# A change to a kernel

A Trainium2 kernel in raw Bass. Each change is traced through the code before it is run; then its result is given, and at the end why.

## The inputs

The reference program's inputs, by name, type and shape:

~~~text
x: float32 [8, 128, 128]
ctx_1024: float32 [8, 128, 128]
L0_attn_in_proj_w: float32 [512, 128]
L0_attn_conv_w: float32 [256, 1, 4]
L0_attn_conv_bias: float32 [256]
L0_attn_x_proj_w: float32 [40, 256]
L0_attn_dt_proj_w: float32 [256, 8]
L0_attn_dt_proj_bias: float32 [256]
L0_attn_A_log: float32 [256, 16]
L0_attn_D_skip: float32 [256]
L0_attn_convb_w: float32 [256, 1, 4]
L0_attn_convb_bias: float32 [256]
L0_attn_x_proj_b_w: float32 [40, 256]
L0_attn_dt_proj_b_w: float32 [256, 8]
L0_attn_dt_proj_b_bias: float32 [256]
L0_attn_A_b_log: float32 [256, 16]
L0_attn_D_b_skip: float32 [256]
L0_attn_out_proj_w: float32 [128, 256]
L0_xattn_Wq: float32 [128, 128]
L0_xattn_Wk: float32 [128, 128]
L0_xattn_Wv: float32 [128, 128]
L0_xattn_Wo: float32 [128, 128]
L0_ffn_gate_w: float32 [128, 8]
L0_ffn_w1: float32 [8, 128, 512]
L0_ffn_w2: float32 [8, 512, 128]
~~~

## The kernel

This version passes the check below. Parts that the changes do not touch are left out, as marked.

~~~python
from contextlib import ExitStack
import concourse.bass as bass
from concourse import mybir
F32 = mybir.dt.float32
BF16 = mybir.dt.bfloat16
U32 = mybir.dt.uint32
ALU = mybir.AluOpType
ACT = mybir.ActivationFunctionType
AX = mybir.AxisListType
P = 128
BANK = 512
EPS = 1e-5
def decoder_layer_kernel(nc, x, ctx_1024, in_proj_w, conv_w, conv_bias, x_proj_w, dt_proj_w, dt_proj_bias,
                         A_log, D_skip, convb_w, convb_bias, x_proj_b_w, dt_proj_b_w, dt_proj_b_bias,
                         A_b_log, D_b_skip, out_proj_w, Wq, Wk, Wv, Wo, gate_w, w1, w2, out):
    B, S, D = x.shape
    T = B * S
    TH = T // 2
    HB = B // 2
    DI = in_proj_w.shape[0] // 2
    NH = DI // P
    N = A_log.shape[1]
    R = dt_proj_w.shape[1]
    K = conv_w.shape[2]
    PAD = K - 1
    SP = S + 2 * PAD
    B3, C0, DT0 = 3 * N, 64, 96
    XM = DT0 + R
    VB = 6
    HEADS = 16
    DH = D // HEADS
    GH = 4
    CH = 8
    LAST = 2 * B + 6
    ROUTE0 = 2 * B + 3
    E = gate_w.shape[1]
    F = w1.shape[2]
    FC = F // P
    CAP = 160
    HC = CAP // 2
    SLOTS = E * CAP
    ST = SLOTS // P
    SCALE = float(DH) ** -0.5
    assert S == P and D == P and TH == BANK and NH == 2 and CH * S == 2 * BANK
    d_slots = nc.dram_tensor("dispatched_tokens", (SLOTS + T, D), F32).ap()
    d_expert = nc.dram_tensor("expert_outputs", (SLOTS + P, D), F32).ap()
    with ExitStack() as ctx:
        def sb(name, shape, dt=F32):
            return ctx.enter_context(nc.sbuf_tensor(name, shape, dt))
        def sem(name):
            return ctx.enter_context(nc.semaphore(name))
        bank = ctx.enter_context(nc.psum_tensor("bank", [P, 8, BANK], F32))
# ... lines 53 to 90 left out
        du = uT
        arena = sb("arena", [P, 12, T])
        head_mask = sb("head_mask", [P, GH])
        k_maskT = sb("k_maskT", [P, B, GH, S])
        k_flat = k_maskT[:, :, :, :].rearrange("p b j k -> p (b j k)")
        v_pad = delta[:, :, :, :].rearrange("p a h t -> p (a h t)").rearrange("p (b h e) -> p b h e", b=B, h=HEADS)
        x1 = x_tok
        x2 = ctx_tok
        stats = sb("stats", [P, B, 6])
        moments = sb("moments", [P, B, 2])
        rstd = sb("rstd", [P, B])
        neg_half = sb("neg_half", [P, B])
        soft_buf = k_flat.rearrange("p (c t) -> p c t", t=T)
        soft = [[(soft_buf[:, 2 * h, :], soft_buf[:, 2 * h + 1, :], arena[:, 8 + h, :]) for h in range(NH)],
                [(soft_buf[:, 2 * h, :], soft_buf[:, 2 * h + 1, :], soft_buf[:, 2 * h, :]) for h in range(NH)]]
        rmax = sb("rmax", [P, 2, CH])
        rsum = sb("rsum", [P, 2, CH])
        route = sb("route", [P, 3, B, E])
        route_b = sb("route_b", [P, 8, B])
        zeros = sb("zeros", [P, D])
        tri = sb("tri", [P, P], BF16)
        ones = sb("ones", [P, P], BF16)
        route_mask_bf = sb("route_mask_bf", [P, B, E], BF16)
        rev_e = sb("rev_e", [P, B, E])
        dump = sb("dump", [P, B])
        slot_u = sb("slot_u", [P, B], U32)
        take_u = sb("take_u", [P, B], U32)
        wk = arena[:, 8, :].rearrange("p (a k d) -> p a k d", a=2, k=K)
        u_pre = delta[:, 1, :, :]
        xi = k_flat[:, 0:NH * B * SP].rearrange("p (h b s) -> p h b s", h=NH, b=B)
        ctxT = arena[:, 10, :]
        dA = [[arena[:, 2 * (g % 2) + h, :] for h in range(NH)] for g in range(2)]
        dBx = [[arena[:, 4 + 2 * (g % 2) + h, :] for h in range(NH)] for g in range(2)]
        hs = [[arena[:, 8 + 2 * (g % 2) + h, :] for h in range(NH)] for g in range(2)]
        wo_pad = arena[:, 11, 0:BANK].rearrange("p (h e) -> p h e", h=HEADS)
        rests = soft_t[0:2 * N, :]
        y_rest = arena[:, 0, 0:BANK]
        yzT = uT[:, 0, :, :]
        res1 = arena[:, 8, :].rearrange("p (b d) -> p b d", b=B)
        x1T = arena[:, 9, :]
        qT = arena[:, 10, :]
        prob = [arena[:, c, :].rearrange("p (h k) -> p h k", h=CH) for c in range(3)]
        probT = [arena[:, 3 + c, :].rearrange("p (h k) -> p h k", h=CH) for c in range(2)]
        outT = [arena[:, 6, BANK * c:BANK * c + BANK] for c in range(2)]
        res2 = arena[:, 8, :].rearrange("p (b d) -> p b d", b=B)
        x2T = arena[:, 9, :]
        xe = arena[:, 0:2, :].rearrange("p a t -> p (a t)")[:, 0:SLOTS].rearrange("p (j d) -> p j d", j=ST)
        xeT = arena[:, 2:4, :].rearrange("p a t -> p (a t)")[:, 0:SLOTS]
        eoT = [arena[:, 9, CAP * k:CAP * k + CAP] for k in range(2)]
        hid = [arena[:, 4 + e, 0:FC * CAP].rearrange("p (c s) -> p c s", c=FC) for e in range(2)]
        eo = arena[:, 6:8, :].rearrange("p a (e s d) -> p (a e) s d", s=2, d=D)
        back = arena[:, 10, :].rearrange("p (b d) -> p b d", b=B)
        res3 = arena[:, 8, :].rearrange("p (b d) -> p b d", b=B)
        y_out = arena[:, 11, :].rearrange("p (b d) -> p b d", b=B)
        mamba_in = [(conv_w, conv_bias, x_proj_w, dt_proj_w, dt_proj_bias, A_log, D_skip),
                    (convb_w, convb_bias, x_proj_b_w, dt_proj_b_w, dt_proj_b_bias, A_b_log, D_b_skip)]
        def col(vec, h):
            return vec_cols[:, NH * vec + h:NH * vec + h + 1]
        x_in, win_in, small_in, wout_in = sem("x_in"), sem("win_in"), sem("small_in"), sem("wout_in")
        conv_w_in, small_gp_in = sem("conv_w_in"), sem("small_gp_in")
        ctx_in, attn_w_in, moe_w_in = sem("ctx_in"), sem("attn_w_in"), sem("moe_w_in")
        full = [sem(f"bank{i}_full") for i in range(8)]
        read = [sem(f"bank{i}_read") for i in range(8)]
        dve, act, pool = sem("dve_steps"), sem("act_steps"), sem("pool_steps")
        ident_ok, consts_ok, dtw_ok, pads_ok = sem("ident_ok"), sem("consts_ok"), sem("dtw_ok"), sem("pads_ok")
        wk_ok, diag_ok, sel_ok, head_mask_ok = sem("wk_ok"), sem("diag_ok"), sem("sel_ok"), sem("head_mask_ok")
        dt_rows_ok, parts_ok, a_exp, a_ok = sem("dt_rows_ok"), sem("parts_ok"), sem("a_exp"), sem("a_ok")
        rest_added = sem("rest_added")
        xpad_ok, conv_ok, silu_ok, e_used = sem("xproj_pad_ok"), sem("conv_ok"), sem("silu_ok"), sem("e_used")
        soft_in, delta_ok, du_ok = sem("softplus_terms"), sem("delta_ok"), sem("du_ok")
        b_bc, b_sb = sem("b_broadcast"), sem("b_in_sbuf")
        u_used = sem("u_used")
        dA_ok, dBx_ok, scanned = sem("dA_ok"), sem("dBx_ok"), sem("scanned")
        turned, acc_ok, part_ok, added = sem("turned"), sem("acc_ok"), sem("y_part_ok"), sem("added")
        var_ok, rstd_ok, x1_ok, x2_ok = sem("var_ok"), sem("rstd_ok"), sem("x1_ok"), sem("x2_ok")
        exp_ok, sums_ok, prob_ok = sem("exp_ok"), sem("sums_ok"), sem("prob_ok")
        av_half = sem("av_half")
        wo_pad_ok, v_zero = sem("wo_pad_ok"), sem("v_zero")
        gate_d, gate_exp, route_mask = sem("gate_shifted"), sem("gate_exp"), sem("route_mask")
        slots_ok, zero_ok, dispatched = sem("slots_ok"), sem("zero_ok"), sem("dispatched")
        xe_in = [sem(f"xe_in{k}") for k in range(2)]
        take_ok, eo_out, y_ok, stored = sem("take_ok"), sem("eo_out"), sem("y_ok"), sem("stored")
        gathered = [sem(f"gathered_pair{k}") for k in range(B // 2)]
        plan = [("xT0", 0), ("xT1", 1), ("winT", 2), ("wkT0", 3)]
        plan += [(f"xi{h}{th}", 2 * h + th) for h in range(NH) for th in range(2)]
        plan += [("u0_0", 4), ("u0_1", 5), ("xproj", 6), ("dtw", 7), ("wkT1", 0), ("woutT", 1), ("qkv", 2), ("woT", 4)]
        plan += [("z00", 3), ("z01", 6), ("z10", 7), ("z11", 0), ("x0_0", 2), ("x0_1", 3), ("c0", 7)]
        plan += [(f"d0{h}{th}", 2 * h + th) for h in range(NH) for th in range(2)]
        plan += [("skip0_0", 7), ("skip0_1", 4), ("skip0_2", 5), ("y_rest", 6), ("u1_0", 2), ("u1_1", 3)]
        scan_from = len(plan)
        plan += [("x1_0", 7), ("x1_1", 7), ("c1", 7)]
        plan += [(f"d1{h}{th}", 7) for h in range(NH) for th in range(2)]
        plan += [("skip1_0", 7), ("skip1_1", 7), ("skip1_2", 7)]
        plan += [(f"yT{h}{th}", 2 * th + h) for th in range(2) for h in range(NH)]
        plan += [("ctxT0", 6), ("ctxT1", 7)]
        plan += [("o0", 4), ("o1", 5), ("k0", 0), ("v0", 1), ("k1", 2), ("v1", 3)]
        plan += [("x1T0", 6), ("q0", 4), ("x1T1", 7), ("s0", 0, 2), ("q1", 5), ("s1", 2, 2)]
        for i in range(LAST):
            if 1 <= i < 2 * B - 1:
                plan += [(f"s{i + 1}", 2 * ((i + 1) % 2), 2)]
            if 2 <= i < 2 * B + 2:
                plan += [(f"pT{i - 2}", 4, 2)]
            if i % 2 == 0 and 4 <= i < 2 * B + 4:
                plan += [(f"av{i // 2 - 2}", 6)]
            if i % 2 == 1 and 5 <= i < 2 * B + 5:
                plan += [(f"wo{i // 2 - 2}", 7)]
            if i == ROUTE0:
                plan += [("x2T0", 0), ("logits0", 1)]
        plan += [("count0", 2), ("x2T1", 3), ("logits1", 4), ("count1", 5)]
        plan += [("xeT0", 0), ("xeT1", 1), ("xeT2", 2)]
        for e in range(E + 2):
            plan += [(f"h{e}", 2 * (e % 2), 2)] if e < E else []
            plan += [(f"eoT{e - 1}", 4 + (e - 1) % 2)] if 1 <= e <= E else []
            plan += [(f"eo{e - 2}", 6 + e % 2)] if e >= 2 else []
        where, before, holder, uses = {}, {}, [None] * 8, [0] * 8
        for n, (name, i, *width) in enumerate(plan):
            if n == scan_from:
                held_at_scan, holder = holder[0:6], [None] * 6 + holder[6:8]
            banks = range(i, i + (width or [1])[0])
            where[name] = (i, uses[i])
            before[name] = sorted({holder[k] for k in banks} - {None})
            uses[i] += 1
            for k in banks:
                holder[k] = name
        def wait_read(eng, name):
            i, n = where[name]
            eng.wait_ge(read[i], n + 1)
        def to_fill(pe, name):
            for old in before[name]:
                wait_read(pe, old)
            return bank[:, where[name][0], :]
        def filled(name, last):
            last.then_inc(full[where[name][0]], 1)
        def to_read(eng, name):
            i, n = where[name]
            eng.wait_ge(full[i], n + 1)
            return bank[:, i, :]
        def was_read(name, last):
            last.then_inc(read[where[name][0]], 1)
        ROWS_AT, C_AT, D_AT, SKIP_AT = (0, 1), 3, (4, 5, 6, 7), (8, 9, 10)
        EXP_AT, REST_AT, ADD_AT, LN_AT, DELTA_AT, DU_AT = (7, 9), (8, 10), (10, 12), 12, (13, 14), (14, 15)
        def half(th):
            return slice(TH * th, TH * th + TH)
        def group(g):
            return slice(HB * g, HB * g + HB)
        def tiles(ap, n):
            return ap.rearrange("p (a c) -> p a c", a=n)
        block = ctx.enter_context(nc.Block())
        @block.sync
        def _(sp):
            sp.dma_start(x_tok[:, :, :], x.rearrange("b s d -> s b d")).then_inc(x_in, 16)
            sp.dma_start(win, in_proj_w.rearrange("(c p) d -> p c d", p=P)).then_inc(win_in, 16)
            for dr in range(2):
                sp.dma_start(cw[:, dr, :, :],
                             mamba_in[dr][0].rearrange("(h p) a k -> p h (a k)", p=P)).then_inc(conv_w_in, 16)
            for dr in range(2):
                _, cb, xp, _, dtb, _, dsk = mamba_in[dr]
                for v, vec in ((dr, cb), (2 + dr, dtb), (4 + dr, dsk)):
                    sp.dma_start(vec_rows[NH * v:NH * v + NH, :],
                                 vec.rearrange("(h p) -> h p", p=P)).then_inc(small_in, 16)
                sp.dma_start(xproj[:, dr, :], xp).then_inc(small_in, 16)
            sp.dma_start(wout, out_proj_w).then_inc(wout_in, 16)
            for n, w in enumerate((Wq, Wk, Wv, Wo)):
                sp.dma_start(wqkvo[:, n, :], w).then_inc(attn_w_in, 16)
            sp.dma_start(ctx_tok[:, :, :], ctx_1024.rearrange("b s d -> s b d")).then_inc(ctx_in, 16)
            sp.dma_start(gate[:, :], gate_w).then_inc(moe_w_in, 16)
            sp.dma_start(w1_sb[:, :, :], w1.rearrange("e d f -> d e f")).then_inc(moe_w_in, 16)
            sp.dma_start(w2_sb[:, :, :, :], w2.rearrange("e (c p) d -> p e c d", p=P)).then_inc(moe_w_in, 16)
            sp.wait_ge(consts_ok, 1)
            sp.dma_start(d_slots[0:SLOTS, :].rearrange("(j p) d -> p j d", p=P),
                         zeros[:, :].unsqueeze(1).to_broadcast([P, ST, D])).then_inc(zero_ok, 16)
            sp.dma_start(d_expert[SLOTS:SLOTS + P, :], zeros[:, :]).then_inc(zero_ok, 16)
            sp.wait_ge(dispatched, 16 * B)
            d_xe = d_slots[0:SLOTS, :].rearrange("(j p) d -> p j d", p=P)
            sp.dma_start(xe[:, 0:4, :], d_xe[:, 0:4, :]).then_inc(xe_in[0], 16)
            sp.dma_start(xe[:, 4:ST, :], d_xe[:, 4:ST, :]).then_inc(xe_in[1], 16)
            d_eo = d_expert[0:SLOTS, :].rearrange("(e s p) d -> p e s d", e=E, s=2)
            for e in range(0, E, 2):
                wait_read(sp, f"eo{e}")
                wait_read(sp, f"eo{e + 1}")
                sp.dma_start(d_eo[:, e:e + 2, :, :], eo[0:HC, e:e + 2, :, :]).then_inc(eo_out, 16)
            for g in range(2):
                sp.wait_ge(y_ok, HB * (g + 1))
                sp.dma_start(out[HB * g:HB * g + HB].rearrange("b s d -> s b d"),
                             y_out[:, group(g), :]).then_inc(stored, 16)
            sp.wait_ge(stored, 32)
        @block.gpsimd
        def _(gp):
            steps = [0]
            def link(ins):
                steps[0] += 1
                ins.then_inc(pool, 1)
                gp.wait_ge(pool, steps[0])
            link(gp.memset(ident[:, :], 0.0))
            gp.affine_select(out=ident[:, :], in_=ident[:, :], compare_op=ALU.not_equal, fill=1.0, base=0,
                             pattern=[[-1, P]], channel_multiplier=1).then_inc(ident_ok, 1)
            for dr in range(2):
                gp.dma_start(dtw[:, dr, :, DT0:XM],
                             mamba_in[dr][3].rearrange("(h p) r -> p h r", p=P)).then_inc(small_gp_in, 16)
                gp.dma_start(a_log[:, dr, :, :],
                             mamba_in[dr][5].rearrange("(h p) n -> p h n", p=P)).then_inc(small_gp_in, 16)
            gp.memset(xT[:, :, 0:PAD], 0.0).then_inc(pads_ok, 1)
            gp.memset(xT[:, :, PAD + S:SP], 0.0).then_inc(pads_ok, 1)
            gp.memset(dtw[:, :, :, 0:DT0], 0.0).then_inc(dtw_ok, 1)
            gp.memset(xi[:, :, :, 0:PAD], 0.0).then_inc(pads_ok, 1)
            gp.memset(xi[:, :, :, PAD + S:SP], 0.0).then_inc(pads_ok, 1)
            gp.memset(xprojT[:, :, :, :], 0.0).then_inc(xpad_ok, 1)
            link(gp.memset(wo_pad, 0.0))
            gp.wait_ge(attn_w_in, 64)
            gp.tensor_copy(wo_pad[:, :, 0:DH], wqkvo[:, 3, :].rearrange("p (h e) -> p h e", h=HEADS)).then_inc(wo_pad_ok, 1)
            gp.memset(zeros[:, :], 0.0).then_inc(consts_ok, 1)
            gp.memset(neg_half[:, :], -0.5).then_inc(consts_ok, 1)
            gp.memset(ones[:, :], 1.0).then_inc(consts_ok, 1)
            link(gp.memset(tri[:, :], 1.0))
            gp.affine_select(out=tri[:, :], in_=tri[:, :], compare_op=ALU.is_ge, fill=0.0, base=0,
                             pattern=[[1, P]], channel_multiplier=-1).then_inc(consts_ok, 1)
            gp.iota(rev_e[:, :, :], pattern=[[0, B], [-1, E]], base=E, channel_multiplier=0,
                    allow_small_or_imprecise_dtypes=True).then_inc(consts_ok, 1)
            gp.iota(dump[:, :], pattern=[[S, B]], base=SLOTS, channel_multiplier=1,
                    allow_small_or_imprecise_dtypes=True).then_inc(consts_ok, 1)
            def dbx_step(g, slot, dr, restarts=False):
                gp.wait_ge(b_sb, g + 1)
                for h in range(NH):
                    if isinstance(g, int) and g == 0:
                        gp.wait_ge(du_ok, h + 1)
                    if not isinstance(g, int) or g >= 2:
                        gp.wait_ge(scanned, NH * (g - 2) + h + 1)
                    if restarts:
                        edge = (S - 1) * dr
                        link(gp.memset(tiles(dA[slot][h], B)[:, :, edge:edge + 1], 0.0))
                    gp.tensor_tensor(dBx[slot][h], du[:, dr, h, :], b_row[:, slot, :], ALU.mult).then_inc(dBx_ok, 1)
            for g in range(N):
                dbx_step(g, g % 2, 0, restarts=g < 2)
                if g in ADD_AT:
                    h = ADD_AT.index(g)
                    gp.wait_ge(e_used, NH + h + 1)
                    relu = soft[1][h][1]
                    gp.tensor_tensor(relu, relu, soft_t[:, :], ALU.add).then_inc(rest_added, 1)
                if g in DELTA_AT:
                    h = DELTA_AT.index(g)
                    _, relu, ln = soft[1][h]
                    gp.wait_ge(soft_in, 3 * NH + h + 1)
# ... lines 333 to 340 left out
            def rstd_of(norm, g):
                gp.wait_ge(var_ok, B * norm + HB * g + HB)
                link(gp.tensor_scalar(rstd[:, group(g)], moments[:, group(g), 1], EPS, None, ALU.add))
                gp.tensor_tensor(rstd[:, group(g)], rstd[:, group(g)], neg_half[:, group(g)],
                                 ALU.pow).then_inc(rstd_ok, 1)
            def rstds(norm):
                for g in range(2):
                    rstd_of(norm, g)
# ... lines 349 to 365 left out
                gp.indirect_dma_start(back[:, b, :], None, d_expert,
                                      bass.IndirectOffsetOnAxis(take_u[:, b:b + 1], 0)).then_inc(gathered[b // 2], 16)
            rstds(2)
        @block.scalar
        def _(sc):
            def evacuate(name, dst, rearranged=lambda ap: ap, func=ACT.Copy, **how):
                was_read(name, sc.activation(dst, rearranged(to_read(sc, name)), func, **how))
            evacuate("xT1", xT[:, group(1), PAD:PAD + S], lambda ap: tiles(ap, HB))
            evacuate("winT", winT[:, :, :], lambda ap: tiles(ap, 2 * NH))
            evacuate("wkT0", wkT[:, 0, :, :], lambda ap: tiles(ap, K))
            for h in (1, 0):
                for th in range(2):
                    evacuate(f"xi{h}{th}", xi[:, h, group(th), PAD:PAD + S], lambda ap: tiles(ap, HB))
            evacuate("dtw", dtT[DT0:XM, :, :, :].rearrange("p a h e -> p (a h) e"),
                     lambda ap: tiles(ap, 2 * NH)[DT0:XM, :, :])
            def silu_u(dr):
                for th in range(2):
                    evacuate(f"u{dr}_{th}", uT[:, dr, 0, half(th)], func=ACT.Silu, bias=col(dr, 0))
                sc.wait_ge(conv_ok, dr + 1)
                sc.activation(uT[:, dr, 1, :], u_pre[:, dr, :], ACT.Silu, bias=col(dr, 1)).then_inc(silu_ok, 1)
            wait_read(sc, "xproj")
            silu_u(0)
            evacuate("qkv", qkvT[:, :, :], lambda ap: tiles(ap[:, 0:3 * D], 3))
            evacuate("woT", woT[:, :, :], lambda ap: tiles(ap, HEADS // GH))
            for h in range(NH):
                for th in range(2):
                    evacuate(f"z{h}{th}", szT[:, h, half(th)], func=ACT.Silu)
            def copy_rows(dr, th):
                sc.activation(rows[C0:XM, half(th)], to_read(sc, f"x{dr}_{th}")[C0:XM, :],
                              ACT.Copy).then_inc(dt_rows_ok, 1)
            def copy_c(dr):
                evacuate(f"c{dr}", c_col[:, dr, :, :], lambda ap: tiles(ap[:, 0:B * N], B))
            def absolute(dr, h, th):
                sc.activation(soft[dr][h][0][:, half(th)], to_read(sc, f"d{dr}{h}{th}"), ACT.Abs,
                              bias=col(2 + dr, h)).then_inc(act, 1)
            def exp_abs(dr, h):
                e = soft[dr][h][0]
                sc.wait_ge(act, 2 * NH * dr + 2 * h + 2)
                sc.activation(e, e, ACT.Exp, scale=-1.0).then_inc(soft_in, 1)
            def log_one_plus(dr, h):
                e, _, ln = soft[dr][h]
                sc.wait_ge(soft_in, 2 * NH * dr + NH)
                if dr:
                    sc.wait_ge(e_used, NH * dr + h + 1)
                sc.activation(ln, e, ACT.Ln, bias=1.0).then_inc(soft_in, 1)
            for th in range(2):
                copy_rows(0, th)
            copy_c(0)
            sc.wait_ge(conv_ok, 2)
            for h in range(NH):
                for th in range(2):
                    absolute(0, h, th)
            sc.wait_ge(small_gp_in, 16 * 4)
            sc.activation(a_neg[:, :, :, :], a_log[:, :, :, :], ACT.Exp).then_inc(a_exp, 1)
            for h in range(NH):
                exp_abs(0, h)
            for h in range(NH):
                log_one_plus(0, h)
            def y_parts(g, n, slot, dr):
                sc.wait_ge(turned, 4 * g + 4)
                if not isinstance(g, int) or g >= 2:
                    sc.wait_ge(added, g - 1)
                for b in range(VB, B):
                    at = DI * (b - VB)
                    last = sc.activation(y_part[:, slot, at:at + DI], bank[:, 5, at:at + DI], ACT.Copy,
                                         scale=c_col[:, dr, b, bass.ds(n, 1)])
                last.then_inc(part_ok, 1)
            def scan_step(g, n, slot, dr):
                sc.wait_ge(b_bc, g + 1)
                if not isinstance(g, int) or g >= 2:
                    sc.wait_ge(dBx_ok, NH * (g - 1))
                sc.activation(b_row[:, slot, :], bank[:, 0:2, :].rearrange("p a t -> p (a t)"),
                              ACT.Copy).then_inc(b_sb, 1)
                inner = slice(1 - dr, S - dr)
                for h in range(NH):
                    if isinstance(g, int) and g == 0:
                        sc.wait_ge(delta_ok, h + 1)
                    if not isinstance(g, int) or g >= 2:
                        sc.wait_ge(scanned, NH * (g - 2) + h + 1)
                    sc.activation(tiles(dA[slot][h], B)[:, :, inner], tiles(delta[:, dr, h, :], B)[:, :, inner],
                                  ACT.Exp, scale=a_neg[:, dr, h, bass.ds(n, 1)]).then_inc(dA_ok, 1)
            sc.wait_ge(a_ok, 1)
            wait_read(sc, "c0")
            for g in range(N):
                scan_step(g, g, g % 2, 0)
                if g == 1:
                    silu_u(1)
                if g >= 2:
                    y_parts(g - 2, g - 2, g % 2, 0)
                if g - 2 in ROWS_AT:
                    copy_rows(1, g - 2)
                if g - 2 == C_AT:
                    copy_c(1)
                if g - 2 in D_AT:
                    h, th = D_AT.index(g - 2) // 2, D_AT.index(g - 2) % 2
                    absolute(1, h, th)
                    evacuate(f"d1{h}{th}", soft[1][h][1][:, half(th)], func=ACT.Relu, bias=col(3, h))
                if g in EXP_AT:
                    exp_abs(1, EXP_AT.index(g))
                if g == LN_AT:
                    for h in range(NH):
                        log_one_plus(1, h)
            sc.wait_ge(delta_ok, 2 * NH)
            for j in range(2):
                scan_step(N + j, j, j, 1)
                y_parts(N + j - 2, N + j - 2, j, 0)
            with sc.Fori(1, N // 2, 1) as i:
                for j in range(2):
                    scan_step(N + 2 * i + j, 2 * i + j, j, 1)
                    y_parts(N + 2 * i + j - 2, 2 * i + j - 2, j, 1)
            for j in range(2):
                y_parts(2 * N - 2 + j, N - 2 + j, j, 1)
            evacuate("y_rest", y_rest)
            for g in range(2):
                evacuate(f"ctxT{g}", ctxT[:, half(g)])
            for g in range(2):
                sc.wait_ge(head_mask_ok, 1)
                src = tiles(to_read(sc, f"k{g}"), HB)
                for j in range(GH):
                    last = sc.activation(k_maskT[:, group(g), j, :], src, ACT.Copy, scale=head_mask[:, j:j + 1])
                was_read(f"k{g}", last)
                evacuate(f"v{g}", v_pad[:, group(g), :, 0:DH].rearrange("p b h e -> p (b h) e"),
                         lambda ap: tiles(ap, HB * HEADS))
            evacuate("x1T1", x1T[:, half(1)])
            evacuate("q1", qT[:, half(1)])
            def route_exp(g):
                sc.wait_ge(gate_d, g + 1)
                sc.activation(route[:, 1, group(g), :], route[:, 0, group(g), :], ACT.Exp).then_inc(gate_exp, 1)
            for i in range(LAST):
                if i < 2 * B:
                    wait_read(sc, f"s{i}")
                    sc.activation(prob[i % 3], prob[i % 3], ACT.Exp, scale=SCALE).then_inc(exp_ok, 1)
                if 2 <= i < 2 * B + 2:
                    c = i - 2
                    to_read(sc, f"pT{c}")
                    if c >= 2:
                        if c % 2:
                            to_read(sc, f"av{c // 2 - 1}")
                        else:
                            sc.wait_ge(av_half, c // 2)
                    was_read(f"pT{c}", sc.activation(probT[c % 2].rearrange("p h k -> p (h k)"),
                                                     bank[:, 4:6, :].rearrange("p a t -> p (a t)"), ACT.Copy))
                if i % 2 == 0 and 4 <= i < 2 * B + 4:
                    b = i // 2 - 2
                    if b >= 2:
                        to_read(sc, f"wo{b - 2}")
                    evacuate(f"av{b}", outT[b % 2])
                if i == ROUTE0 + 1:
                    route_exp(0)
            evacuate("x2T1", x2T[:, half(1)])
            route_exp(1)
            evacuate("xeT0", xeT[:, 0:BANK])
            evacuate("xeT2", xeT[:, 2 * BANK:SLOTS], lambda ap: ap[:, 0:SLOTS - 2 * BANK])
            for e in range(E):
                to_read(sc, f"h{e}")
                if e >= 2:
                    to_read(sc, f"eoT{e - 2}")
                i = where[f"h{e}"][0]
                was_read(f"h{e}", sc.activation(
                    hid[e % 2], bank[:, i:i + 2, :].rearrange("p a (c s) -> p (a c) s", c=2)[:, :, 0:CAP], ACT.Relu))
        @block.tensor
        def _(pe):
            def turn(dst, src):
                return pe.transpose(dst, src, ident[0:src.shape[0], 0:src.shape[0]])
            def turn_group(name, sources):
                dst = to_fill(pe, name)
                for n, src in enumerate(sources):
                    last = turn(dst[0:src.shape[1], src.shape[0] * n:src.shape[0] * (n + 1)], src)
                filled(name, last)
            pe.wait_ge(ident_ok, 1)
            pe.wait_ge(x_in, 16)
            for g in range(2):
                turn_group(f"xT{g}", [x_tok[:, b, :] for b in range(HB * g, HB * g + HB)])
            pe.wait_ge(win_in, 16)
            turn_group("winT", [win[:, c, :] for c in range(2 * NH)])
            pe.wait_ge(wk_ok, K)
            turn_group("wkT0", [wk[:, 0, k, :] for k in range(K)])
            pe.wait_ge(pads_ok, 4)
            for g in range(2):
                wait_read(pe, f"xT{g}")
            wait_read(pe, "winT")
            def project_in(name, c, th):
                dst = to_fill(pe, name)
                filled(name, pe.matmul(dst, winT[:, c, :], xT[:, group(th), PAD:PAD + S], start=True, stop=True))
# ... lines 550 to 552 left out
            def conv(dr):
                wait_read(pe, f"wkT{dr}")
                for th in range(2):
                    dst = to_fill(pe, f"u{dr}_{th}")
                    for k in range(K):
                        off = k if dr == 0 else 2 * PAD - k
                        last = pe.matmul(dst, wkT[:, dr, k, :], xT[:, group(th), off:off + S],
                                         start=(k == 0), stop=(k == K - 1))
                    filled(f"u{dr}_{th}", last)
# ... lines 562 to 564 left out
            RX = R + 2 * N
# ... lines 566 to 582 left out
            def project_rows(dr, th):
                wait_read(pe, f"u{dr}_{th}")
                pe.wait_ge(silu_ok, dr + 1)
                dst = to_fill(pe, f"x{dr}_{th}")
                for h in range(NH):
                    last = pe.matmul(dst[0:XM, :], xprojT[:, dr, h, :], uT[:, dr, h, half(th)],
                                     start=(h == 0), stop=(h == NH - 1))
                filled(f"x{dr}_{th}", last)
            def turn_c(dr):
                pe.wait_ge(dt_rows_ok, 2 * dr + 2)
                dst = to_fill(pe, f"c{dr}")
                for b in range(B):
                    last = pe.transpose(dst[:, N * b:N * b + N], rows[C0:C0 + N, S * b:S * b + S],
                                        ident[C0:C0 + N, C0:C0 + N])
                filled(f"c{dr}", last)
            def project_delta(dr, h, th):
                pe.wait_ge(dt_rows_ok, 2 * dr + th + 1)
                dst = to_fill(pe, f"d{dr}{h}{th}")
                filled(f"d{dr}{h}{th}", pe.matmul(dst, dtT[DT0:XM, dr, h, :], rows[DT0:XM, half(th)],
                                                  start=True, stop=True))
# ... lines 603 to 627 left out
            def to_all(dr, n, done):
                for th in range(2):
                    last = pe.matmul(bank[:, th, :], sel[:, bass.ds(n, 1), :].rearrange("p a m -> p (a m)"),
                                     parts[:, dr, half(th)], start=True, stop=True)
                last.then_inc(done, 1)
            def add_part(g, slot):
                pe.wait_ge(part_ok, g + 1)
                return pe.matmul(bank[:, 6, :], ident[:, :], y_part[:, slot, :], start=False, stop=False,
                                 skip_group_check=True)
# ... lines 637 to 668 left out
            for g in range(N):
                if g == N - 2:
                    pe.wait_ge(parts_ok, 2)
                scan_step(g, g % 2, (0, g + 2) if g < N - 2 else (1, g + 2 - N))
                if g in ROWS_AT:
                    project_rows(1, ROWS_AT.index(g))
                if g == C_AT:
                    turn_c(1)
                if g in D_AT:
                    project_delta(1, D_AT.index(g) // 2, D_AT.index(g) % 2)
                if g in SKIP_AT:
                    pair = SKIP_AT.index(g)
                    skip(1, pair)
                    if pair == VB // 2 - 1:
# ... lines 683 to 715 left out
            def turn_x1(g):
                pe.wait_ge(x1_ok, HB * (g + 1))
                turn_group(f"x1T{g}", [x1[:, b, :] for b in range(HB * g, HB * g + HB)])
            def queries(g):
                wait_read(pe, f"x1T{g}")
                dst = to_fill(pe, f"q{g}")
                filled(f"q{g}", pe.matmul(dst, qkvT[:, 0, :], x1T[:, half(g)], start=True, stop=True))
# ... lines 723 to 732 left out
            def scores(i):
                b, c = i // 2, i % 2
                to_fill(pe, f"s{i}")
                wait_read(pe, f"k{b // HB}")
                wait_read(pe, f"q{b // HB}")
                for g in (2 * c, 2 * c + 1):
                    rows = slice(32 * g, 32 * g + 32)
                    last = pe.matmul(bank[:, g, :], qT[rows, S * b:S * b + S],
                                     k_maskT[rows, b, :, :].rearrange("p j k -> p (j k)"), start=True, stop=True)
                filled(f"s{i}", last)
            def turn_probs(i):
                pe.wait_ge(prob_ok, i + 1)
                to_fill(pe, f"pT{i}")
                for h in range(CH):
                    last = turn(bank[:, 4 + h // 4, S * (h % 4):S * (h % 4) + S], prob[i % 3][:, h, :])
                filled(f"pT{i}", last)
# ... lines 749 to 761 left out
            def gate_logits(g):
                pe.wait_ge(x2_ok, HB * (g + 1))
                turn_group(f"x2T{g}", [x2[:, b, :] for b in range(HB * g, HB * g + HB)])
                pe.wait_ge(moe_w_in, 48)
                dst = to_fill(pe, f"logits{g}")
                wait_read(pe, f"x2T{g}")
                for b in range(HB):
                    t0 = TH * g + S * b
                    last = pe.matmul(dst[:, E * b:E * b + E], x2T[:, t0:t0 + S], gate[:, :], start=True, stop=True)
                filled(f"logits{g}", last)
# ... lines 772 to 840 left out
        def _(ve):
            steps = [0]
            def link(ins):
                steps[0] += 1
                ins.then_inc(dve, 1)
                ve.wait_ge(dve, steps[0])
            def evacuate(name, dst, rearranged=lambda ap: ap):
                was_read(name, ve.tensor_copy(dst, rearranged(to_read(ve, name))))
# ... lines 849 to 856 left out
            def conv(dr):
                pre = tiles(u_pre[:, dr, :], B)
                for k in range(K):
                    off = k if dr == 0 else 2 * PAD - k
                    src, tap = xi[:, 1, :, off:off + S], cw[:, dr, 1, k:k + 1]
                    if k == 0:
                        link(ve.tensor_scalar(pre, src, tap, None, ALU.mult))
                    else:
                        last = ve.scalar_tensor_tensor(pre, src, tap, pre, ALU.mult, ALU.add)
                        if k < K - 1:
                            link(last)
                last.then_inc(conv_ok, 1)
# ... lines 869 to 877 left out
                ve.tensor_copy(xp_j[:, :, N * r:N * r + N], by_j[:, :, R:R + N])
            ve.tensor_copy(xp_j[:, :, C0:C0 + N], by_j[:, :, R + N:R + 2 * N])
            ve.tensor_copy(xp_j[:, :, DT0:XM], by_j[:, :, 0:R])
            was_read("xproj", ve.tensor_copy(vec_cols[:, :], src[:, 256:256 + 6 * NH]))
            evacuate("wkT1", wkT[:, 1, :, :], lambda ap: tiles(ap, K))
            evacuate("woutT", woutT[:, :, :], lambda ap: tiles(ap[:, 0:NH * P], NH))
            wait_read(ve, "xproj")
            for dr in range(2):
                for h in range(NH):
                    last = ve.tensor_scalar(diag_d[:, dr, h, :], ident[:, :], col(4 + dr, h), None, ALU.mult)
            last.then_inc(diag_ok, 1)
            link(ve.tensor_reduce(sel_id[:, :], ident[0:B3, 0:B3].rearrange("p (r n) -> p n r", r=3), AX.X, ALU.add))
            ve.tensor_copy(sel[:, :, :], sel_id[:, :].unsqueeze(2).to_broadcast([B3, N, P])).then_inc(sel_ok, 1)
            ve.tensor_reduce(head_mask[:, :], ident[:, :].rearrange("p (g j i) -> p j g i", g=4, j=GH),
                             AX.XY, ALU.add).then_inc(head_mask_ok, 1)
            conv(1)
            def split_rows(dr, th):
                cols = half(th)
                src = to_read(ve, f"x{dr}_{th}")
                link(ve.tensor_copy(parts[:, dr, cols], src[0:B3, :]))
                ve.wait_ge(dt_rows_ok, 2 * dr + th + 1)
                was_read(f"x{dr}_{th}", ve.tensor_tensor(rests[:, cols], src[0:2 * N, :],
                                                         parts[0:2 * N, dr, cols], ALU.subtract))
                wait_read(ve, f"x{dr}_{th}")
                link(ve.tensor_copy(parts[0:2 * N, dr, cols], rests[:, cols]))
                link(ve.tensor_tensor(rests[0:N, cols], rests[0:N, cols], parts[0:N, dr, cols], ALU.subtract))
                last = ve.tensor_copy(parts[0:N, dr, cols], rests[0:N, cols])
                if th:
                    last.then_inc(parts_ok, 1)
                    ve.wait_ge(parts_ok, dr + 1)
                else:
                    link(last)
            def log1p_rest(dr, h):
                e = soft[dr][h][0]
                ve.wait_ge(soft_in, 2 * NH * dr + h + 1)
                link(ve.tensor_scalar(soft_t[:, :], e, 1.0, -1.0, ALU.add, ALU.add))
                ve.tensor_tensor(soft_t[:, :], e, soft_t[:, :], ALU.subtract).then_inc(e_used, 1)
            def weigh_u(dr, h):
                ve.wait_ge(delta_ok, NH * dr + h + 1)
                ve.wait_ge(u_used, dr + 1)
                ve.tensor_tensor(du[:, dr, h, :], delta[:, dr, h, :], uT[:, dr, h, :], ALU.mult).then_inc(du_ok, 1)
            for th in range(2):
                split_rows(0, th)
            for h in range(NH):
                for th in range(2):
                    src = to_read(ve, f"d0{h}{th}")
                    ve.wait_ge(act, 2 * h + th + 1)
                    was_read(f"d0{h}{th}", ve.tensor_scalar(soft[0][h][1][:, half(th)], src, col(2, h), 0.0,
                                                            ALU.add, ALU.max))
            ve.wait_ge(a_exp, 1)
            ve.tensor_scalar(a_neg[:, :, :, :], a_neg[:, :, :, :], -1.0, None, ALU.mult).then_inc(a_ok, 1)
            for h in range(NH):
                log1p_rest(0, h)
                ve.wait_ge(e_used, h + 1)
                relu = soft[0][h][1]
                link(ve.tensor_tensor(relu, relu, soft_t[:, :], ALU.add))
            for h in range(NH):
                _, relu, ln = soft[0][h]
                ve.wait_ge(soft_in, NH + h + 1)
                ve.tensor_tensor(delta[:, 0, h, :], relu, ln, ALU.add).then_inc(delta_ok, 1)
                weigh_u(0, h)
            for pair in range(VB // 2):
                evacuate(f"skip0_{pair}", acc[:, 2 * pair:2 * pair + 2, :], lambda ap: tiles(ap, 2))
            def scan_step(g, slot, dr):
                for h in range(NH):
                    ve.wait_ge(dA_ok, NH * g + h + 1)
                    ve.wait_ge(dBx_ok, NH * g + h + 1)
                    if not isinstance(g, int) or g >= 2:
                        ve.wait_ge(turned, 4 * (g - 1))
                    o, a, v = hs[slot][h], dA[slot][h], dBx[slot][h]
                    if dr:
                        o, a, v = o[:, ::-1], a[:, ::-1], v[:, ::-1]
                    ve.tensor_tensor_scan(o, a, v, 0.0, ALU.mult, ALU.add).then_inc(scanned, 1)
            def sum_y(g, n, dr):
                for b in range(VB):
                    ve.wait_ge(turned, 4 * g + b // 2 + 1)
                    if isinstance(g, int) and g == 0:
                        wait_read(ve, f"skip0_{b // 2}")
                    else:
                        ve.wait_ge(acc_ok, VB * (g - 1) + b + 1)
                    at = DI * (b % 2)
                    ve.scalar_tensor_tensor(acc[:, b, :], bank[:, 2 + b // 2, at:at + DI],
                                            c_col[:, dr, b, bass.ds(n, 1)], acc[:, b, :],
                                            ALU.mult, ALU.add).then_inc(acc_ok, 1)
            wait_read(ve, "c0")
            for g in range(N):
                scan_step(g, g % 2, 0)
                if g >= 1:
                    sum_y(g - 1, g - 1, 0)
                if g - 2 in ROWS_AT:
                    split_rows(1, g - 2)
                if g - 1 in SKIP_AT:
                    k = SKIP_AT.index(g - 1)
                    src = tiles(to_read(ve, f"skip1_{k}"), 2)
                    ve.wait_ge(acc_ok, VB * g)
                    pair = acc[:, 2 * k:2 * k + 2, :]
                    was_read(f"skip1_{k}", ve.tensor_tensor(pair, src, pair, ALU.add))
                    wait_read(ve, f"skip1_{k}")
                if g in REST_AT:
                    h = REST_AT.index(g)
                    if h:
                        ve.wait_ge(rest_added, h)
                    log1p_rest(1, h)
                if g in DU_AT:
                    weigh_u(1, DU_AT.index(g))
            wait_read(ve, "c1")
            for j in range(2):
                scan_step(N + j, j, 1)
                sum_y(N + j - 1, (N + j - 1) % N, j)
            with ve.Fori(1, N // 2, 1) as i:
                for j in range(2):
                    scan_step(N + 2 * i + j, j, 1)
                    sum_y(N + 2 * i + j - 1, 2 * i + j - 1, 1)
            sum_y(2 * N - 1, N - 1, 1)
            for th in range(2):
                for h in range(NH):
                    wait_read(ve, f"z{h}{th}")
                    src = to_read(ve, f"yT{h}{th}")
                    was_read(f"yT{h}{th}", ve.tensor_tensor(yzT[:, h, half(th)], src, szT[:, h, half(th)], ALU.mult))
            def moments_of(res, b):
                link(ve.bn_stats(stats[:, b, :], res[:, b, :]))
                ve.bn_aggr(moments[:, b, :], stats[:, b, :]).then_inc(var_ok, 1)
            def normalize(res, dst, norm, g, done):
                ve.wait_ge(rstd_ok, 2 * norm + g + 1)
                for b in range(HB * g, HB * g + HB):
                    ve.tensor_scalar(dst[:, b, :], res[:, b, :], moments[:, b, 0:1], rstd[:, b:b + 1],
                                     ALU.subtract, ALU.mult).then_inc(done, 1)
            for g in range(2):
                src = tiles(to_read(ve, f"o{g}"), HB)
                was_read(f"o{g}", ve.tensor_tensor(res1[:, group(g), :], src, x_tok[:, group(g), :], ALU.add))
                wait_read(ve, f"o{g}")
                for b in range(HB * g, HB * g + HB):
                    moments_of(res1, b)
            normalize(res1, x1, 0, 0, x1_ok)
            evacuate("x1T0", x1T[:, half(0)])
            normalize(res1, x1, 0, 1, x1_ok)
            evacuate("q0", qT[:, half(0)])
            def shift_scores(i):
                c = i % 2
                to_read(ve, f"s{i}")
                src = bank[:, 2 * c:2 * c + 2, :].rearrange("p a (j k) -> p (a j) k", j=GH)
                if i >= 3:
                    to_read(ve, f"pT{i - 3}")
                if i >= 2:
                    wait_read(ve, f"s{i - 2}")
                link(ve.tensor_reduce(rmax[:, c, :], src, AX.X, ALU.max))
                was_read(f"s{i}", ve.tensor_tensor(prob[i % 3], src, rmax[:, c, :].unsqueeze(2).to_broadcast([P, CH, S]),
                                                   ALU.subtract))
            def sum_exps(i):
                ve.wait_ge(exp_ok, i + 1)
                if i >= 2:
                    ve.wait_ge(prob_ok, i - 1)
                link(ve.tensor_reduce(rsum[:, i % 2, :], prob[i % 3], AX.X, ALU.add))
                ve.reciprocal(rsum[:, i % 2, :], rsum[:, i % 2, :]).then_inc(sums_ok, 1)
            def over_e(ap):
                return ap.unsqueeze(2).to_broadcast([P, HB, E])
            def choose_expert(g):
                bs = group(g)
                top, chosen = (route_b[:, k, bs] for k in (0, 1))
                shifted, scratch = route[:, 0, bs, :], route[:, 2, bs, :]
                logits = tiles(to_read(ve, f"logits{g}")[:, 0:HB * E], HB)
                link(ve.tensor_reduce(top, logits, AX.X, ALU.max))
                ve.tensor_tensor(shifted, logits, over_e(top), ALU.subtract).then_inc(gate_d, 1)
                was_read(f"logits{g}", ve.tensor_tensor(scratch, logits, over_e(top), ALU.is_ge))
                wait_read(ve, f"logits{g}")
                link(ve.tensor_tensor(scratch, scratch, rev_e[:, bs, :], ALU.mult))
                link(ve.tensor_reduce(chosen, scratch, AX.X, ALU.max))
                ve.tensor_tensor(route_mask_bf[:, bs, :], rev_e[:, bs, :], over_e(chosen),
                                 ALU.is_equal).then_inc(route_mask, 1)
            def place_tokens(g):
                bs = group(g)
                chosen, total, p_top, place, fits, slot, take = (route_b[:, k, bs] for k in range(1, 8))
                e_exp, scratch = route[:, 1, bs, :], route[:, 2, bs, :]
                ve.wait_ge(route_mask, g + 1)
                counts = tiles(to_read(ve, f"count{g}")[:, 0:HB * E], HB)
                was_read(f"count{g}", ve.tensor_tensor(scratch, counts, route_mask_bf[:, bs, :], ALU.mult))
                wait_read(ve, f"count{g}")
                link(ve.tensor_reduce(place, scratch, AX.X, ALU.add))
                ve.tensor_scalar(fits, place, float(CAP), None, ALU.is_le)
                link(ve.scalar_tensor_tensor(slot, chosen, -float(CAP), place, ALU.mult, ALU.add))
                link(ve.tensor_scalar(take, slot, float(CAP * E - 1 - SLOTS), None, ALU.add))
# ... lines 1059 to 1103 left out
_INS = ["x", "ctx_1024", "L0_attn_in_proj_w", "L0_attn_conv_w", "L0_attn_conv_bias", "L0_attn_x_proj_w",
# ... lines 1105 to 1108 left out
def kernel(**inputs):
# ... lines 1110 to 1115 left out
    for name in _INS:
        a = _np.ascontiguousarray(inputs[name])
        arrays[f"in_{name}"] = a
        args.append(nc.dram_tensor(f"in_{name}", a.shape, _mybir.dt.from_np(a.dtype), kind="ExternalInput").ap())
    shape = inputs["x"].shape
    args.append(nc.dram_tensor("out_0", shape, _mybir.dt.from_np(_np.dtype("float32")), kind="ExternalOutput").ap())
# ... lines 1122 to 1125 left out
~~~

## The check

Each version is built for the chip and then run in the instruction-level simulator with its race detector on. The run must end, and the outputs must be finite and agree with the reference within bounds. A version can fail by a data race, a semaphore race, a deadlock, NaN or inf, wrong values, a read of memory that it has not written, or a refusal by the build. The simulator fills memory that was never written with NaN and refuses most reads of bytes that still belong to an earlier tile.

## Change 1, to the kernel above

~~~diff
--- before.py
+++ after.py
@@ -178,9 +178,9 @@
         plan += [(f"d0{h}{th}", 2 * h + th) for h in range(NH) for th in range(2)]
         plan += [("skip0_0", 7), ("skip0_1", 4), ("skip0_2", 5), ("y_rest", 6), ("u1_0", 2), ("u1_1", 3)]
         scan_from = len(plan)
-        plan += [("x1_0", 7), ("x1_1", 7), ("c1", 7)]
+        plan += [("x1_0", 7), ("x1_1", 7)]
         plan += [(f"d1{h}{th}", 7) for h in range(NH) for th in range(2)]
-        plan += [("skip1_0", 7), ("skip1_1", 7), ("skip1_2", 7)]
+        plan += [("c1", 7), ("skip1_0", 7), ("skip1_1", 7), ("skip1_2", 7)]
         plan += [(f"yT{h}{th}", 2 * th + h) for th in range(2) for h in range(NH)]
         plan += [("ctxT0", 6), ("ctxT1", 7)]
         plan += [("o0", 4), ("o1", 5), ("k0", 0), ("v0", 1), ("k1", 2), ("v1", 3)]
@@ -227,8 +227,8 @@
             return bank[:, i, :]
         def was_read(name, last):
             last.then_inc(read[where[name][0]], 1)
-        ROWS_AT, C_AT, D_AT, SKIP_AT = (0, 1), 3, (4, 5, 6, 7), (8, 9, 10)
-        EXP_AT, REST_AT, ADD_AT, LN_AT, DELTA_AT, DU_AT = (7, 9), (8, 10), (10, 12), 12, (13, 14), (14, 15)
+        ROWS_AT, C_AT, D_AT, SKIP_AT = (0, 2), 8, (4, 5, 6, 7), (9, 10, 11)
+        EXP_AT, REST_AT, ADD_AT, LN_AT, DELTA_AT, DU_AT = (7, 9), (8, 10), (9, 11), 12, (13, 14), (14, 15)
         def half(th):
             return slice(TH * th, TH * th + TH)
         def group(g):
@@ -453,7 +453,7 @@
                 if g >= 2:
                     y_parts(g - 2, g - 2, g % 2, 0)
                 if g - 2 in ROWS_AT:
-                    copy_rows(1, g - 2)
+                    copy_rows(1, ROWS_AT.index(g - 2))
                 if g - 2 == C_AT:
                     copy_c(1)
                 if g - 2 in D_AT:
@@ -965,7 +965,7 @@
                 if g >= 1:
                     sum_y(g - 1, g - 1, 0)
                 if g - 2 in ROWS_AT:
-                    split_rows(1, g - 2)
+                    split_rows(1, ROWS_AT.index(g - 2))
                 if g - 1 in SKIP_AT:
                     k = SKIP_AT.index(g - 1)
                     src = tiles(to_read(ve, f"skip1_{k}"), 2)
~~~

### Trace

1. Hunks in order.
 - Plan: on bank 7, `c1` moves from after `x1_1` to after the four `d1` fills, before `skip1_0`.
 - Constants: ROWS_AT (0,1)→(0,2), C_AT 3→8, SKIP_AT (8,9,10)→(9,10,11), ADD_AT (10,12)→(9,11). D_AT, EXP_AT, REST_AT, LN_AT, DELTA_AT and DU_AT stay.
 - ACT and DVE: `copy_rows` and `split_rows` take `ROWS_AT.index(g - 2)`.
 Touched: bank 7, `full[7]`, `read[7]`, `dt_rows_ok`, `rows`, `parts`, `soft_t`, `c_col`, `acc`, `e_used`, `rest_added`.

2. Does PE fill bank 7 in plan order? Its trips give x1_0 at g=0, x1_1 at 2, d1 at 4, 5, 6, 7, c1 at 8, and skip1_0..2 at 9, 10, 11. This equals the new plan, so the `where` and `before` counts match the order in which `filled` and `was_read` fire. Each fill waits for the previous holder's read, so increments of `read[7]` from ACT and DVE cannot overlap. `wait_read(ve, "c1")` takes its new count from `where`.

3. Is the half index right? At g=2 the index is 0 and at g=4 it is 1; the old `g - 2` would have given 2. Both consumers use the index, and PE already had `ROWS_AT.index(g)`. `dt_rows_ok` still goes to 3, then 4.

4. Can the rows handoff stall? PE g=2 `project_rows(1,1)` needs x1_0 read by DVE g=2, which needs `dt_rows_ok` 3 from ACT g=2. ACT g=2 needs `b_bc` 3, requested by PE's step 0 through `(0, g + 2)`, and turned 4. DVE g=2 needs `turned` 8, a step-1 value. At PE g=4, `project_delta(1,0,0)` needs x1_1 read by DVE g=4. That needs ACT g=4 (`b_bc` 5, from step 2) and `turned` 16 (step 3). Nothing points to a later PE step. The body of PE `scan_step` is left out; its order is not guessed at beyond its arguments.

5. Does moving c1 close a cycle? PE g=8 `turn_c(1)` waits for d1_11, read at ACT g=9. PE g=9 `skip(1,0)` waits for c1, read at ACT g=10. ACT g=10 needs `b_bc` 11 (step 8), `dBx_ok` 18 (Pool g=8), scanned 17 and 18 (DVE g=8) and turned 36 (step 8). c1 itself is filled at step 8. The distance is that of d1: filled at g, read by ACT at g+2. No cycle appears.

6. Are `rows` still intact at g=8? `copy_rows(1, ·)` writes disjoint halves at ACT 2 and 4, and no later writer under that name is printed. Could `rows` share bytes with `soft_t`, which DVE rewrites at g=8? The allocation is left out; nothing printed shows such sharing.

7. Skips: DVE reads skip1_k at g=10, 11, 12, after `acc_ok >= VB*g`, and waits on its own read before the next `sum_y`. PE g=10 waits for DVE g=10, which needs `turned` 40 from step 9. `u_used` 2 is first wanted at DVE g=14; the code after the last pair, now g=11, is left out.

8. ADD at Pool g=9 waits `e_used` 3, from DVE g=8, which waits `soft_in` 5 from ACT g=7 (EXP_AT). DVE 8 uses dBx of trip 8, already issued. Pool g=11 waits `e_used` 4 from DVE g=10. That waits `rest_added` 1 (Pool 9), `soft_in` 6 (ACT 9) and skip1_0 (step 5's chain); none needs Pool 11. ACT g=12 needs `e_used` 4, already on its way.

9. Is `relu` complete before the earlier Pool add? For h=0 it is ACT's d1_01 evacuation at g=7. PE step 6 waits for its read, then step 7 broadcasts row 9; ACT copies it, and Pool's `dbx_step(9)` waits `b_sb` 10. For h=1, step 8's `turn_c` waits for d1_11, step 9 broadcasts row 11, and Pool 11 waits `b_sb` 12. Semaphores order both. `soft_t` is rewritten at DVE 10 only after `rest_added` 1.

10. Late users: `c_col` for direction 1 is written at ACT g=10. DVE waits `c1` before its reverse loop. ACT's later `y_parts` needs `turned` from PE steps past the g=9 wait for c1's read. `parts_ok` 2 is raised at DVE g=4, well before PE's wait at g=14.

11. Forecast: no fault among the printed lines. The riskiest access is the earlier Pool add into `relu`, closed by `gp.wait_ge(e_used, NH + h + 1)` plus the `b_sb` chain; the left-out `rows` allocation remains the main doubt. A pass is expected.

Verdict before the run: it passes the check (chance of passing: 88 in 100).

### Result

The version passed the check.

## Why change 1 passed

A near version deadlocked:

~~~text
DeadlockException: Deadlock detected!
simulate(): machine quiescent with 15 timeline(s) still parked — deadlock:
  Core 0: ACT waits for PE, PE waits for ACT.
  The program has branches, so an instruction said to be still to come may never run.
  Core 0: ACT is stuck at I-528 (Activation, kernel.py:399): bank7_full (Sem116) is 6 and must be >= 8. PE I-1257 (Matmult, kernel.py:601) would add 1, but PE is stuck at it; 21 more instructions would add to it.
[cut]
~~~

From that version to this one:

~~~diff
--- before.py
+++ after.py
@@ -179,7 +179,7 @@
         plan += [("skip0_0", 7), ("skip0_1", 4), ("skip0_2", 5), ("y_rest", 6), ("u1_0", 2), ("u1_1", 3)]
         scan_from = len(plan)
-        plan += [("x1_0", 7), ("x1_1", 7), ("c1", 7)]
+        plan += [("x1_0", 7), ("x1_1", 7)]
         plan += [(f"d1{h}{th}", 7) for h in range(NH) for th in range(2)]
-        plan += [("skip1_0", 7), ("skip1_1", 7), ("skip1_2", 7)]
+        plan += [("c1", 7), ("skip1_0", 7), ("skip1_1", 7), ("skip1_2", 7)]
         plan += [(f"yT{h}{th}", 2 * th + h) for th in range(2) for h in range(NH)]
         plan += [("ctxT0", 6), ("ctxT1", 7)]
@@ -229,5 +229,5 @@
             last.then_inc(read[where[name][0]], 1)
         ROWS_AT, C_AT, D_AT, SKIP_AT = (0, 2), 8, (4, 5, 6, 7), (9, 10, 11)
-        EXP_AT, REST_AT, ADD_AT, LN_AT, DELTA_AT, DU_AT = (7, 9), (8, 10), (9, 11), 11, (12, 13), (13, 14)
+        EXP_AT, REST_AT, ADD_AT, LN_AT, DELTA_AT, DU_AT = (7, 9), (8, 10), (9, 11), 12, (13, 14), (14, 15)
         def half(th):
             return slice(TH * th, TH * th + TH)
~~~

The place where the change could most easily have broken is bank 7. The plan's order there must equal the order in which PE issues the fills, because `where` and `before` turn the plan into wait counts. With `C_AT` at 8, PE fills `x1_0` (trip 0), `x1_1` (2), the four `d1` (4 to 7), then `c1` (8). The line `plan += [("c1", 7), ("skip1_0", 7), ...]` says the same.

Bank 7 has four earlier uses (`dtw`, `z10`, `c0`, `skip0_0`), so the first `d1` is the seventh fill here and `absolute` waits for `full[7] >= 7`.

The near version already had `C_AT` 8 but kept `c1` before `d1` in the plan. `c1` was then counted seventh and the first `d1` eighth. That explains the message: ACT needs `bank7_full` at 8 and it is 6, with `x1_1` the last fill. PE is stuck at the Matmult that would add 1, likely `project_delta(1, 0, 0)`, since `to_fill` waits there for a read of `c1`. PE fills `c1` only four trips later, and ACT reads it later still.

The rule comes from the code; the PE half of the cycle is read from it, since the message is cut. The near version's other constants act from trip 11 on, after the stall.

The trace in hindsight. Step 2 decided it: it checked PE's fill order against the plan, which is exactly where the near version failed. Step 5 closed the remaining wait, for the read of `c1`.

Three numbers are false. Step 4, "turned 8": DVE trip 2 needs at most 4*1 + 3 = 7. Step 4, "`turned` 16": trip 4 needs 4*3 + 3 = 15. Step 7, "`turned` 40": trip 10 needs 4*9 + 3 = 39. `sum_y` stops at `VB` = 6, three pairs, so the conclusions stand.

Step 10's trip 14 rests on `N` being 16, the second dimension of `A_log`. Step 6 left the allocation of `rows` open, and steps 4 and 7 rested on left-out PE code. The pass shows no fault there in the simulator; it settles nothing about the chip.

To carry over. When a fill of a shared PSUM bank is moved to another trip, list the bank's fills in the order PE issues them and compare with the plan that numbers them, since one misplaced name makes a wait depend on a fill still to come.
